# A change to a kernel

A Trainium2 kernel in raw Bass for eight cores. Each change is traced through the code before it is run; then its result is given, and at the end why.

## The inputs

From the reference program:

~~~python
kernel_name = 'mk_recurrent_d1_jaxref_2048_b49f12'
def setup_inputs(seed: int = 0):
    np.random.seed(seed)
    _w = jnp.asarray
    def _L0_attn_setup():
        import jax, jax.numpy as jnp
        import numpy as np
        Q_HEADS = 32
        KV_HEADS = 8
        HEAD_DIM = 64
        D_MODEL = 2048
        BATCH = 1
        SEQ = 2048
        def _alibi_bias(n, g, dtype):
            pos = jnp.arange(n)
            rel = -jnp.abs(pos[None, :] - pos[:, None]).astype(dtype)
            slopes = 2.0 ** (-jnp.arange(g, dtype=dtype) / g)
            return slopes[None, :, None, None, None] * rel[None, None, None]
        key = jax.random.key(seed)
        ks = jax.random.split(key, 6)
        s = 0.02
        return {'hidden_states': jax.random.normal(ks[0], (BATCH, SEQ, D_MODEL), jnp.float32), 'Wq': jax.random.normal(ks[1], (D_MODEL, D_MODEL), jnp.float32) * s, 'bq': jnp.zeros((D_MODEL,), jnp.float32), 'Wk': jax.random.normal(ks[2], (HEAD_DIM * KV_HEADS, D_MODEL), jnp.float32) * s, 'bk': jnp.zeros((HEAD_DIM * KV_HEADS,), jnp.float32), 'Wv': jax.random.normal(ks[3], (HEAD_DIM * KV_HEADS, D_MODEL), jnp.float32) * s, 'bv': jnp.zeros((HEAD_DIM * KV_HEADS,), jnp.float32), 'Wo': jax.random.normal(ks[4], (D_MODEL, D_MODEL), jnp.float32) * s}
    _L0_attn_in = _L0_attn_setup()
    def _L0_ffn_setup():
        import jax, jax.numpy as jnp
        import numpy as np
        from jax import lax
        TOP_K = 2
        NORM_TOPK = True
        W_SCALE = 0.02
        key = jax.random.key(seed)
        k1, k2, k3, k4 = jax.random.split(key, 4)
        B, S, D = (4, 2048, 2048)
        E, H = (8, 1408)
        x = jax.random.normal(k1, (B, S, D), dtype=jnp.float32)
        gate_up_proj = jax.random.normal(k2, (E, 2 * H, D), dtype=jnp.float32) * W_SCALE
        down_proj = jax.random.normal(k3, (E, D, H), dtype=jnp.float32) * W_SCALE
        router_w = jax.random.normal(k4, (E, D), dtype=jnp.float32) * W_SCALE
        return {'x': x, 'gate_up_proj': gate_up_proj, 'down_proj': down_proj, 'router_w': router_w}
    _L0_ffn_in = _L0_ffn_setup()
    _d = {
        "L0_attn_hidden_states": _L0_attn_in["hidden_states"],
        "L0_attn_Wq": _L0_attn_in["Wq"],
        "L0_attn_bq": _L0_attn_in["bq"],
        "L0_attn_Wk": _L0_attn_in["Wk"],
        "L0_attn_bk": _L0_attn_in["bk"],
        "L0_attn_Wv": _L0_attn_in["Wv"],
        "L0_attn_bv": _L0_attn_in["bv"],
        "L0_attn_Wo": _L0_attn_in["Wo"],
        "L0_ffn_gate_up_proj": _L0_ffn_in["gate_up_proj"],
        "L0_ffn_down_proj": _L0_ffn_in["down_proj"],
        "L0_ffn_router_w": _L0_ffn_in["router_w"],
    }
    _x0 = _d["L0_attn_hidden_states"]
    _d["L0_attn_hidden_states"] = jax.random.normal(jax.random.fold_in(jax.random.key(seed), 1), (4, 4096, 2048), dtype=_x0.dtype)
    del _x0
    return _d
~~~

## The kernel

This version passes the check below. Parts that the changes do not touch are left out, as marked.

~~~python
import contextlib
import numpy as np
import concourse.bass as bass
import concourse.mybir as mybir
from concourse.bass_utils import run_bass_kernel_spmd
F32 = mybir.dt.float32
BF16 = mybir.dt.bfloat16
I32 = mybir.dt.int32
AF = mybir.ActivationFunctionType
ALU = mybir.AluOpType
AX = mybir.AxisListType.X
D = 2048
S = 4096
NB = 4
OWN = 2048
NTOK = 2304
NT = NTOK // 128
NG = 4
NE = 8
NH = 1408
EPS = 1e-5
BIGC = 65536.0
SLOPES = [2.0 ** (-g / NG) for g in range(NG)]
WIN = [104, 124, 148, 176]
TABW = 128 + 2 * max(WIN)
NSLOT = 64
NUNIT = 4 * NSLOT
LEAD = 5
LAG = 3
NEB = 4
NBLK = 23
NSUB = 2 * NBLK
C_IDX, C_IDXB, C_KT, C_LT = 0, 128, 256, 320
C_BC = 384
C_OFG = C_BC + NBLK * 8
C_P = C_OFG + 22
C_TOK = C_P + 1
C_TRI = C_TOK + 16
NRC = C_TRI + 128
def unit_of(i):
    s = i // 4
    o = s // 4
    return o, s % 4, i % 4, o // 4, o % 4
def pieces(g, c, u):
    w = WIN[g]
    q0, q1 = max(0, 128 * u - w), min(512, 128 * u + 128 + w)
    out = [(4 * c + u, q0, q1 - q0, 0)]
    rel, e0, e1 = [(-1, 0, w), (-2, 0, w - 128), (5, 640 - w, 512), (4, 512 - w, 512)][u]
    if e1 > e0 and 4 * c + rel >= 0:
        out.append((4 * c + rel, e0, e1 - e0, q1 - q0))
    return out
def pv_parts(g, c, u):
    out, w = [], WIN[g]
    front = min(512, 128 * u + w) if u else 0
    for kb, q0, n, col in pieces(g, c, u):
        cut = min(max(front, q0), q0 + n)
        for a, b in ((q0, cut), (cut, q0 + n)):
            if b > a:
                out.append([kb, a, b - a, col + a - q0, u == 0 and not out, False])
        front = max(front, q0 + n)
    out[-1][5] = u == 3
    return out
def columns(g, c, u):
    return sum(p[2] for p in pieces(g, c, u))
def build_program():
    nc = bass.Bass("TRN2", target_bir_lowering=False)
    X = nc.dram_tensor("X", [NTOK, D], F32, kind="ExternalInput").ap()
    WQ = nc.dram_tensor("WQ", [16, 128, 16, 128], F32, kind="ExternalInput").ap()
    WK = nc.dram_tensor("WK", [4, 128, 16, 128], F32, kind="ExternalInput").ap()
    WV = nc.dram_tensor("WV", [128, 16, 512], F32, kind="ExternalInput").ap()
    WO = nc.dram_tensor("WO", [4, 128, 16, 512], F32, kind="ExternalInput").ap()
    BQ = nc.dram_tensor("BQ", [128, 16], F32, kind="ExternalInput").ap()
    BK = nc.dram_tensor("BK", [128, 4], F32, kind="ExternalInput").ap()
    BV = nc.dram_tensor("BV", [128, 512], F32, kind="ExternalInput").ap()
    GUP = nc.dram_tensor("GUP", [NE * 22 * 128, 2048], F32, kind="ExternalInput").ap()
    DWN = nc.dram_tensor("DWN", [NE * 11 * 128, 2048], F32, kind="ExternalInput").ap()
    RC = nc.dram_tensor("RC", [128, NRC], F32, kind="ExternalInput").ap()
    RTR = nc.dram_tensor("RTR", [128, 16, 8], F32, kind="ExternalInput").ap()
    EYE = nc.dram_tensor("EYE", [128, 128], F32, kind="ExternalInput").ap()
    TAB = nc.dram_tensor("TAB", [NG, 128, 4, TABW], F32, kind="ExternalInput").ap()
    OUT = nc.dram_tensor("OUT", [OWN, D], F32, kind="ExternalOutput").ap()
    XN = nc.dram_tensor("XN", [OWN, D], BF16, kind="Internal").ap()
    TOK = nc.dram_tensor("TOK", [NSUB * 128, 1], I32, kind="Internal").ap()
    YD = nc.dram_tensor("YD", [NSUB * 128, D], F32, kind="Internal").ap()
    SPS = nc.dram_tensor("SPS", [16, 128, D], BF16, kind="Internal").ap()
    es = contextlib.ExitStack()
    with es:
        sem = lambda name: es.enter_context(nc.semaphore(name))
        sems = lambda name, n: [sem(f"{name}{i}") for i in range(n)]
        alloc = lambda st: (lambda name, shape, dt: st.enter_context(nc.sbuf_tensor(name, shape, dt)))
        sConst, sEye, sRtr = sem("sConst"), sem("sEye"), sem("sRtr")
        sX = sems("sX", 3)
        sOne = sem("sOne")
        sVar = sem("sVar")
        sStd = sem("sStd")
# ... lines 96 to 105 left out
        sKs = sem("sKs")
        sKn = sem("sKn")
        sKr = sem("sKr")
        sVc = sem("sVc")
        sWq = sems("sWq", 2)
        sQ = sem("sQ")
        sQe = sem("sQe")
        sQs = sem("sQs")
        sQn = sem("sQn")
        sQr = sem("sQr")
        sNegc = sem("sNegc")
        sTab = sems("sTab", 2)
        sSc = sem("sSc")
        sEx = sem("sEx")
        sMv = sem("sMv")
        sPv = sem("sPv")
        sHs = sem("sHs")
        sLn = sem("sLn")
        sRz = sem("sRz")
        sAo = sem("sAo")
        sWO = sems("sWO", 2)
        sO = sem("sO")
# ... lines 128 to 158 left out
        sSB = sems("sSB", 2)
        sCm = sem("sCm")
        sGb = sem("sGb")
        sOut = sem("sOut")
        sOS = sems("sOS", 2)
        sBar = sem("sBar")
        sbuf = alloc(es)
        eye = sbuf("eye", [128, 128], BF16)
        eyef = sbuf("eyef", [8, 8], F32)
        halfones = sbuf("halfones", [128, 2, 128], BF16)
        bq8 = sbuf("bq8", [128, 16], F32)
        bk_sb = sbuf("bk_sb", [128, 4], F32)
        negc = sbuf("negc", [128, NSLOT], F32)
        hc = sbuf("hc", [128, NSLOT], F32)
        hs = sbuf("hs", [128, NSLOT], F32)
        qm = sbuf("qm", [128, NSLOT, 2], F32)
        kq = sbuf("kq", [128, 4, 5, 2], F32)
        kmx = sbuf("kmx", [128, 4, 2], F32)
        kmh = sbuf("kmh", [128, 4, 2], F32)
        gd = sbuf("gd", [128, 6, 4, 2], F32)
        rtr = sbuf("rtr", [128, 16, 8], BF16)
        L = sbuf("L", [128, 16, 8], F32)
        tokz = sbuf("tokz", [NSUB, 128], I32)
        tokid = sbuf("tokid", [128, 16], I32)
        w12 = sbuf("w12", [128, 2, 16], F32)
        slot_i = sbuf("slot_i", [128, 2, 16], I32)
        toki = sbuf("toki", [128, NSUB], I32)
        ig = sbuf("ig", [128, NBLK, 22], I32)
        idw = sbuf("idw", [128, NBLK, 11], I32)
        pp = [es.enter_context(nc.psum_tensor(f"pp{i}", [128, 2, 512], F32)) for i in range(4)]
        es1 = contextlib.ExitStack()
# ... lines 190 to 192 left out
        wq = sbuf1("wq", [128, 2, 16, 128], BF16)
        sq = sbuf1("sq", [128, 2, 512], BF16)
        es2 = contextlib.ExitStack()
        sbuf2 = alloc(es2)
# ... lines 197 to 219 left out
        eb = sbuf1("eb", [128, NEB, 2, TABW], BF16)
        rz = sbuf1("rz", [128, 512], F32)
# ... lines 222 to 230 left out
        aoT = qT
# ... lines 232 to 255 left out
        bank = lambda i: pp[i // 2][:, i % 2, :]
# ... lines 257 to 260 left out
        chunk_n = lambda g: 128 * len(chunk_tiles[g])
        xt_chunk = lambda g, k: xnT[:, k, g * 512:g * 512 + 512] if g < 4 else nxT[:, k, :]
        def xt_tile(T):
            return xnT[:, :, T * 128:(T + 1) * 128] if T < 16 else nxT[:, :, (T - 16) * 128:(T - 15) * 128]
        def barrier(e, n):
            e.nop().then_inc(sBar, 1)
            e.wait_ge(sBar, 5 * n)
        def sp_program(e):
            def load(T):
                if T >= 3:
                    e.wait_ge(sXn, T - 2)
                e.dma_start(out=xbuf[:, T % 3, :], in_=X[T * 128:(T + 1) * 128, :]).then_inc(sX[T % 3], 16)
# ... lines 273 to 292 left out
            e.dma_start(out=toki[:], in_=TOK.rearrange("(j p) o -> p (j o)", p=128),
                        allow_slow_non_contiguous=True).then_inc(sTi, 16)
            for i in range(64):
                n, m = i // 16, i % 16
# ... lines 297 to 314 left out
        def sp_moe(e):
            for b in range(NBLK):
                for j in range(2):
                    e.wait_ge(sYe, b * 8 + j * 4 + 4)
                    r0 = (2 * b + j) * 128
                    e.dma_start(out=YD[r0:r0 + 128, :], in_=yb[:, j, :]).then_inc(sYs[j], 16)
            e.wait_ge(sYs[0], 16 * NBLK)
            e.wait_ge(sYs[1], 16 * NBLK)
        def sp_out(e, i):
            e.wait_ge(sOut, i + 1)
            e.dma_start(out=OUT[i * 128:(i + 1) * 128, :], in_=outb[:, i % 2, :]).then_inc(sOS[i % 2], 16)
        def pool_program(e):
# ... lines 327 to 334 left out
            e.wait_ge(sVe, NT)
            e.wait_ge(sKr, 20)
            e.wait_ge(sLc, 4)
            e.wait_ge(sXS[0], 96)
# ... lines 339 to 344 left out
            for c in range(2):
                for i in range(16):
                    e.indirect_dma_start(
                        out=TOK, out_offset=bass.IndirectOffsetOnAxis(ap=slot_i[:, c, i:i + 1], axis=0),
                        in_=tokid[:, i:i + 1], in_offset=None).then_inc(sSc2, 16)
            for o in range(2, 16):
                e.wait_ge(sQ, 4 * (o - 1))
                e.dma_start(out=wq[:, o % 2, :, :], in_=WQ[o]).then_inc(sWq[o % 2], 16)
                if o in (7, 11):
                    g = (o + 1) // 4
                    e.wait_ge(sMv, 64 * (g - 1))
                    e.dma_start(out=tab[:, g % 2, :, :], in_=TAB[g]).then_inc(sTab[g % 2], 16)
            e.wait_ge(sQ, NSLOT)
            for n in range(2):
                e.dma_start(out=woT[:, n, :, :], in_=WO[n]).then_inc(sWO[n], 16)
# ... lines 360 to 362 left out
            e.wait_ge(sIdx, 1)
            e.wait_ge(sAo, NSLOT)
            pool_tokens(e, 0)
            pool_gates(e, 0, last_gup)
# ... lines 367 to 382 left out
        def pool_tokens(e, b):
            for j in range(2):
                e.indirect_dma_start(out=xg[:, j, :], out_offset=None, in_=XN,
                                     in_offset=bass.IndirectOffsetOnAxis(ap=toki[:, 2 * b + j:2 * b + j + 1], axis=0)
                                     ).then_inc(sXg, 16)
        def pool_gates(e, b, last_gup):
            for hg in range(11):
                if b:
                    e.wait_ge(sGU, (b - 1) * 11 + hg + 1)
                for hf in range(2):
                    c = 2 * hg + hf
                    e.indirect_dma_start(
                        out=gupw[:, hg, hf * 2048:(hf + 1) * 2048], out_offset=None, in_=GUP,
                        in_offset=bass.IndirectOffsetOnAxis(ap=ig[:, b, c:c + 1], axis=0),
                        bounds_check=last_gup, oob_is_err=False).then_inc(sGW[hg], 16)
        def pool_moe(e, last_gup, last_dwn):
            for b in range(NBLK):
# ... lines 400 to 404 left out
                for k in range(11):
                    if b and k == 0:
                        e.wait_ge(sDn, 8 * b)
                    e.indirect_dma_start(
                        out=dwnw[:, k, :], out_offset=None, in_=DWN,
                        in_offset=bass.IndirectOffsetOnAxis(ap=idw[:, b, k:k + 1], axis=0),
                        bounds_check=last_dwn, oob_is_err=False).then_inc(sDW[k], 16)
        def pe_transpose_tile(e, T):
            e.wait_ge(sXn, T + 1)
            for hf in range(2):
                j = 2 * T + hf
                if j >= 2:
                    e.wait_ge(sTe, j - 1)
                for kk in range(8):
                    k = hf * 8 + kk
                    mm = e.transpose(bankh(j % 2)[:, kk * 128:(kk + 1) * 128],
                                     xnb[:, T % 3, k * 128:(k + 1) * 128], eye[:])
                mm.then_inc(sTp, 1)
        def pe_v(e, T):
            if T == 0:
                e.wait_ge(sWv, 64)
            e.wait_ge(sTe, 2 * T + 2)
            if T >= 2:
                e.wait_ge(sVe, T - 1)
            if T % 4 == 0 and 1 <= T // 4 <= 4:
                e.wait_ge(sLe, T // 4)
            if T % 4 == 1 and 1 <= T // 4 <= 4:
                e.wait_ge(sLc, T // 4)
            xt = xt_tile(T)
            for k in range(16):
                mm = e.matmul(bank(2 + T % 2), xt[:, k, :], wv[:, k, :], start=(k == 0), stop=(k == 15))
            mm.then_inc(sV, 1)
        def pe_k(e, g, m):
            j = 4 * g + m
            if g == 0:
                e.wait_ge(sWk[m], 16)
            if j >= 2:
                e.wait_ge(sKe, j - 1)
            for k in range(16):
                mm = e.matmul(bank(4 + m % 2)[:, 0:chunk_n(g)], wk[:, m, k, :], xt_chunk(g, k),
                              start=(k == 0), stop=(k == 15))
            mm.then_inc(sK, 1)
        def pe_knorm(e, g, m):
            j = 4 * g + m
            e.wait_ge(sKs, j + 1)
            if j:
                e.wait_ge(sKr, j)
            n = chunk_n(g)
            e.matmul(bank(6)[:, 0:n], halfones[:, 0, :], sq[:, j % 2, 0:n], start=True, stop=True)
            e.matmul(bank(7)[:, 0:n], halfones[:, 1, :], sq[:, j % 2, 0:n], start=True, stop=True).then_inc(sKn, 1)
        def pe_logits(e, g):
            e.wait_ge(sVe, 4 * g + 3)
            if g == 0:
                e.wait_ge(sRtr, 16)
            for k in range(16):
                mm = e.matmul(bank(2)[0:8, :], rtr[:, k, :], xnT[:, k, g * 512:(g + 1) * 512],
                              start=(k == 0), stop=(k == 15))
            mm.then_inc(sLg, 1)
        def pe_logits_turn(e, g):
            e.wait_ge(sLe, g + 1)
            e.wait_ge(sVe, 4 * g + 4)
            for i in range(4):
                mm = e.transpose(bank(3)[:, i * 8:(i + 1) * 8], lgf[0:8, i * 128:(i + 1) * 128], eyef[0:8, 0:8])
            mm.then_inc(sLt, 1)
        def pe_ranks(e):
            e.wait_ge(sRm, 1)
            rk = bank(0)[:, 0:128].rearrange("p (i x) -> p i x", i=16)
            e.matmul(rk, trib[:], mskb[:], start=True, stop=False)
            for j in range(15):
                e.matmul(rk[:, j + 1:16, :], oneb[:], mskb[:, j, :].unsqueeze(1).to_broadcast([128, 15 - j, 8]),
                         start=False, stop=(j == 14))
            for i in range(16):
                mm = e.matmul(bank(1)[:, 0:8], oneb[:], mskb[:, i, :], start=(i == 0), stop=(i == 15))
            mm.then_inc(sRk, 1)
        def pe_q(e, s, k0, k1):
            o, c = s // 4, s % 4
            if k0 == 0:
                if c == 0:
                    e.wait_ge(sWq[o % 2], 16 * (o // 2 + 1))
                if s:
                    e.wait_ge(sQr, s)
                else:
                    e.wait_ge(sKr, 20)
            for k in range(k0, k1):
                mm = e.matmul(bank(6), wq[:, o % 2, k, :], xnT[:, k, c * 512:(c + 1) * 512],
                              start=(k == 0), stop=(k == 15))
            if k1 == 16:
                mm.then_inc(sQ, 1)
        def pe_qnorm(e, s):
            e.wait_ge(sQs, s + 1)
            e.matmul(bank(6), halfones[:, 0, :], sq[:, s % 2, :], start=True, stop=True)
            e.matmul(bank(7), halfones[:, 1, :], sq[:, s % 2, :], start=True, stop=True).then_inc(sQn, 1)
        def pe_scores(e, i):
            o, c, u, g, pr = unit_of(i)
            if i >= 2:
                e.wait_ge(sEx, i - 1)
            if u == 0:
                e.wait_ge(sQe, i // 4 + 1)
            for kb, q0, n, col in pieces(g, c, u):
                for hh in range(2):
                    r = slice(64 * hh, 64 * hh + 64)
                    mm = e.matmul(pp[i % 2][:, hh, col:col + n], kT[r, pr, kb * 128:(kb + 1) * 128],
                                  qT[r, o, c * 512 + q0:c * 512 + q0 + n], start=True, stop=True)
            mm.then_inc(sSc, 1)
        def pe_pv(e, i):
            o, c, u, g, pr = unit_of(i)
            e.wait_ge(sMv, i + 1)
            if u == 0 and i:
                e.wait_ge(sAo, i // 4)
            for kb, q0, n, col, first, last in pv_parts(g, c, u):
                for hh in range(2):
                    mm = e.matmul(pp[2][:, hh, q0:q0 + n],
                                  v[:, kb, pr, hh:hh + 2, :].rearrange("p a b -> p (a b)"),
                                  eb[:, i % NEB, hh, col:col + n], start=first, stop=last)
            mm.then_inc(sPv, 1)
        def pe_program(e):
            e.wait_ge(sEye, 16)
            pe_transpose_tile(e, 0)
            e.wait_ge(sOne, 1)
            e.wait_ge(sConst, 64)
            for g in range(5):
                for T in chunk_tiles[g]:
                    if T + 1 < NT:
                        pe_transpose_tile(e, T + 1)
                    pe_v(e, T)
                pe_k(e, g, 0)
                pe_k(e, g, 1)
                pe_knorm(e, g, 0)
                pe_k(e, g, 2)
                pe_knorm(e, g, 1)
                if g < 4:
                    pe_logits(e, g)
                pe_k(e, g, 3)
                pe_knorm(e, g, 2)
                if g < 4:
                    pe_logits_turn(e, g)
                pe_knorm(e, g, 3)
            for s in range(LEAD):
                pe_q(e, s, 0, 16)
                if s == 1:
                    pe_ranks(e)
                if s + 1 < LEAD:
                    pe_qnorm(e, s)
            e.wait_ge(sSlot, 1)
            for i in range(NUNIT + LAG):
                s, u = i // 4, i % 4
                if i < NUNIT:
                    pe_scores(e, i)
                if u == 1 and s + LEAD - 1 < NSLOT:
                    pe_qnorm(e, s + LEAD - 1)
                if s + LEAD < NSLOT:
                    if u == 2:
                        pe_q(e, s + LEAD, 0, 4)
                    if u == 3:
                        pe_q(e, s + LEAD, 4, 16)
                if i >= LAG:
                    pe_pv(e, i - LAG)
            e.wait_ge(sAo, NSLOT)
            for i in range(64):
                n, m = i // 16, i % 16
                if m == 0:
                    e.wait_ge(sWO[n % 2], 16 * (n // 2 + 1))
                if i >= 4:
                    e.wait_ge(sOe, i - 3)
                for t in range(16):
                    mm = e.matmul(bank(i % 4), aoT[:, t, m * 128:(m + 1) * 128], woT[:, n % 2, t, :],
                                  start=(t == 0), stop=(t == 15))
                mm.then_inc(sO, 1)
            barrier(e, 1)
            pe_moe(e)
        def pe_tokens(e, b):
            e.wait_ge(sXg, 32 * (b + 1))
            for q in range(4):
                tb = b * 4 + q
                if tb >= 2:
                    e.wait_ge(sTc, tb - 1)
                for kk in range(4):
                    for j in range(2):
                        k = q * 4 + kk
                        mm = e.transpose(bankh(6 + tb % 2)[:, kk * 256 + j * 128:kk * 256 + j * 128 + 128],
                                         xg[:, j, k * 128:(k + 1) * 128], eye[:])
                mm.then_inc(sTb, 1)
        def pe_moe(e):
            pe_tokens(e, 0)
            for b in range(NBLK):
                e.wait_ge(sTc, 4 * (b + 1))
                for hg in range(11):
# ... lines 592 to 595 left out
                    for k in range(16):
                        e.matmul(bank(gi % 3)[:, 0:256], gupw[:, hg, k * 256:k * 256 + 128], xTb[:, k, :],
                                 start=(k == 0), stop=False)
                        mm = e.matmul(bank(gi % 3)[:, 256:512], gupw[:, hg, k * 256 + 128:k * 256 + 256], xTb[:, k, :],
                                      start=False, stop=(k == 15))
                    mm.then_inc(sGU, 1)
                if b + 1 < NBLK:
                    pe_tokens(e, b + 1)
                e.wait_ge(sHe, 11 * (b + 1))
                for j in range(2):
                    for n in range(4):
# ... lines 607 to 609 left out
                        for k in range(11):
                            if j == 0 and n == 0:
                                e.wait_ge(sDW[k], 16 * (b + 1))
                            mm = e.matmul(bank(3 + d % 3), he[:, k, j * 128:(j + 1) * 128],
                                          dwnw[:, k, n * 512:(n + 1) * 512], start=(k == 0), stop=(k == 10))
                        mm.then_inc(sDn, 1)
        def act_std(e, T):
            e.wait_ge(sVar, T + 1)
            e.activation(stat[:, T, 2:3], stat[:, T, 1:2], AF.Sqrt).then_inc(sStd, 1)
        def act_turned(e, T):
            xt = xt_tile(T)
            for hf in range(2):
                j = 2 * T + hf
                e.wait_ge(sTp, j + 1)
                e.activation(xt[:, hf * 8:hf * 8 + 8, :],
                             bankh(j % 2).rearrange("p (a b) -> p a b", a=8), AF.Identity).then_inc(sTe, 1)
        def act_exp(e, i):
            o, c, u, g, pr = unit_of(i)
            n = columns(g, c, u)
            e.wait_ge(sSc, i + 1)
            if i >= NEB:
                e.wait_ge(sPv, i - NEB + 1)
            if i % 16 == 0:
                e.wait_ge(sNegc, o + 1)
                e.activation(hs[:, 4 * o:4 * o + 4], hc[:, 4 * o:4 * o + 4], AF.Exp).then_inc(sHs, 1)
            e.activation(eb[:, i % NEB, :, 0:n], pp[i % 2][:, :, 0:n], AF.Exp,
                         bias=negc[:, i // 4:i // 4 + 1]).then_inc(sEx, 1)
        def act_recip(e, s):
            e.wait_ge(sPv, 4 * s + 4)
            e.wait_ge(sHs, s // 4 + 1)
            if s:
                e.wait_ge(sAo, s)
            e.activation(rz[0:64, :], pp[2][64:128, 0, :], AF.Ln, scale=hs[64:128, s:s + 1])
            e.activation(rz[64:128, :], pp[2][0:64, 1, :], AF.Ln, scale=hs[0:64, s:s + 1]).then_inc(sLn, 1)
            e.wait_ge(sLn, s + 1)
            e.activation(rz[:], rz[:], AF.Exp, bias=hc[:, s:s + 1], scale=-1.0).then_inc(sRz, 1)
        def act_program(e):
            for T in range(3):
                act_std(e, T)
            act_turned(e, 0)
            e.wait_ge(sConst, 64)
            for g in range(5):
                n = chunk_n(g)
                for T in chunk_tiles[g]:
                    if T + 1 < NT:
                        act_turned(e, T + 1)
                    if T + 3 < NT:
                        act_std(e, T + 3)
                for m in range(4):
                    j = 4 * g + m
                    kd = kT[:, m, g * 512:g * 512 + n]
                    e.wait_ge(sK, j + 1)
                    e.activation(kd, bank(4 + m % 2)[:, 0:n], AF.Identity, bias=bk_sb[:, m:m + 1]).then_inc(sKe, 1)
                    e.wait_ge(sKe, j + 1)
                    if j >= 2:
                        e.wait_ge(sKn, j - 1)
                    e.activation(sq[:, j % 2, 0:n], kd, AF.Square).then_inc(sKs, 1)
            e.wait_ge(sGp, 1)
            e.activation(w12[:, 0, :], rv[:, 6, :], AF.Sigmoid).then_inc(sSg, 1)
            for i in range(NUNIT + LAG):
                s, u = i // 4, i % 4
                if i < NUNIT:
                    act_exp(e, i)
                if u == 2 and s:
                    act_recip(e, s - 1)
            for i in range(64):
                e.wait_ge(sO, i + 1)
                if i >= 8:
                    e.wait_ge(sSm[i % 8], 16 * (i // 8))
                e.activation(sm[:, i % 8, :], bank(i % 4), AF.Identity).then_inc(sOe, 1)
            barrier(e, 1)
            for b in range(NBLK):
                for hg in range(11):
                    gi = b * 11 + hg
                    e.wait_ge(sGU, gi + 1)
                    if gi >= 2:
                        e.wait_ge(sHe, gi - 1)
                    e.activation(silu_t[:, gi % 2, :], bank(gi % 3)[:, 0:256], AF.Silu).then_inc(sSi, 1)
                for j in range(2):
                    for n in range(4):
                        d = b * 8 + j * 4 + n
                        e.wait_ge(sDn, d + 1)
                        if b and n == 0:
                            e.wait_ge(sYs[j], 16 * b)
                        e.activation(yb[:, j, n * 512:(n + 1) * 512], bank(3 + d % 3), AF.Identity).then_inc(sYe, 1)
            for i in range(16):
                e.wait_ge(sCm, i + 1)
                e.activation(gbuf[:, i % 2, :], gbuf[:, i % 2, :], AF.Silu).then_inc(sGb, 1)
        chain = [0]
        def link(e, ins):
            ins.then_inc(sVc, 1)
            chain[0] += 1
            e.wait_ge(sVc, chain[0])
        def dve_stats(e, T):
            e.wait_ge(sX[T % 3], 16 * (T // 3 + 1))
            for i in range(4):
                bn = e.bn_stats(st6[:, T % 2, i, :], xbuf[:, T % 3, i * 512:(i + 1) * 512])
            link(e, bn)
            link(e, e.bn_aggr(stat[:, T, 0:2], st6[:, T % 2].rearrange("p a b -> p (a b)")))
            e.tensor_scalar(stat[:, T, 1:2], stat[:, T, 1:2], EPS, None, ALU.add).then_inc(sVar, 1)
        def dve_norm(e, T):
            e.wait_ge(sStd, T + 1)
            link(e, e.reciprocal(stat[:, T, 3:4], stat[:, T, 2:3]))
            link(e, e.scalar_tensor_tensor(stat[:, T, 4:5], stat[:, T, 0:1], -1.0, stat[:, T, 3:4],
                                           ALU.mult, ALU.mult))
            if T >= 3:
                e.wait_ge(sTp, 2 * (T - 2))
                e.wait_ge(sXS[T % 3], 16 * (T // 3))
            e.tensor_scalar(xnb[:, T % 3, :], xbuf[:, T % 3, :], stat[:, T, 3:4], stat[:, T, 4:5],
                            ALU.mult, ALU.add).then_inc(sXn, 1)
        def dve_v(e, T):
            e.wait_ge(sV, T + 1)
            e.tensor_tensor(v[:, T, :, 0:3:2, :], bank(2 + T % 2).rearrange("p (a c b) -> p a c b", a=4, c=2),
                            bvb[:].rearrange("p (a c b) -> p a c b", a=4, c=2), ALU.add).then_inc(sVe, 1)
        def dve_kmax(e, g, m):
            e.wait_ge(sKn, 4 * g + m + 1)
            e.tensor_reduce(kq[:, m, g, :], pp[3][:, :, 0:chunk_n(g)], axis=AX, op=ALU.max).then_inc(sKr, 1)
        def dve_q(e, s):
            o, c = s // 4, s % 4
            dst = qT[:, o, c * 512:(c + 1) * 512]
            e.wait_ge(sQ, s + 1)
            if s == 0:
                e.wait_ge(sOne, 2)
                e.wait_ge(sXS[0], 96)
                e.wait_ge(sXS[1], 80)
                e.wait_ge(sXS[2], 80)
            e.tensor_scalar(dst, bank(6), 0.125, bq8[:, o:o + 1], ALU.mult, ALU.add).then_inc(sQe, 1)
            e.wait_ge(sQe, s + 1)
            if s >= 2:
                e.wait_ge(sQn, s - 1)
            else:
                e.wait_ge(sKn, 20)
            e.tensor_tensor(sq[:, s % 2, :], dst, dst, ALU.mult).then_inc(sQs, 1)
        def dve_qmax(e, s):
            e.wait_ge(sQn, s + 1)
            e.tensor_reduce(qm[:, s, :], pp[3][:], axis=AX, op=ALU.max).then_inc(sQr, 1)
            if s % 4 == 3:
                e.wait_ge(sQr, s + 1)
                dve_guard(e, s // 4)
        def dve_guard(e, o):
            pr = o % 4
            qv = qm[:, 4 * o:4 * o + 4, :]
            km = kmx[:, pr, :].unsqueeze(1).to_broadcast([128, 4, 2])
            kh = kmh[:, pr, :].unsqueeze(1).to_broadcast([128, 4, 2])
            G = lambda i: gd[:, i, :, :]
            e.tensor_tensor(G(0), qv, km, ALU.mult)
            link(e, e.scalar_tensor_tensor(G(1), qv, 4.0, kh, ALU.mult, ALU.add))
            link(e, e.reciprocal(G(2), G(1)))
            link(e, e.tensor_tensor(G(3), G(0), G(2), ALU.mult))
            link(e, e.tensor_tensor(G(4), G(1), G(3), ALU.add))
            link(e, e.reciprocal(G(2), G(4)))
            link(e, e.tensor_tensor(G(3), G(0), G(2), ALU.mult))
            link(e, e.scalar_tensor_tensor(G(5), G(4), 0.25, G(3), ALU.mult, ALU.add))
            link(e, e.tensor_reduce(gd[:, 1, :, 0:1].rearrange("p a o -> p (a o)"), G(5), axis=AX, op=ALU.max))
            e.tensor_scalar(hc[:, 4 * o:4 * o + 4], gd[:, 1, :, 0:1].rearrange("p a o -> p (a o)"), 0.5, None,
                            ALU.mult)
            e.tensor_scalar(negc[:, 4 * o:4 * o + 4], gd[:, 1, :, 0:1].rearrange("p a o -> p (a o)"), -1.0, None,
                            ALU.mult).then_inc(sNegc, 1)
        def dve_mult(e, i):
            o, c, u, g, pr = unit_of(i)
            n = columns(g, c, u)
            if i % 64 == 0:
                e.wait_ge(sTab[g % 2], 16 * (g // 2 + 1))
            e.wait_ge(sEx, i + 1)
            e.tensor_tensor(eb[:, i % NEB, :, 0:n], eb[:, i % NEB, :, 0:n],
                            tab[:, g % 2, u, 0:n].unsqueeze(1).to_broadcast([128, 2, n]), ALU.mult).then_inc(sMv, 1)
        def dve_finish(e, s):
            o, c = s // 4, s % 4
            cols = slice(c * 512, (c + 1) * 512)
            e.wait_ge(sRz, s + 1)
            e.tensor_tensor(aoT[0:64, o, cols], pp[2][0:64, 0, :], rz[0:64, :], ALU.mult)
            e.tensor_tensor(aoT[64:128, o, cols], pp[2][64:128, 1, :], rz[64:128, :],
                            ALU.mult).then_inc(sAo, 1)
        def bc(ap2):
            return ap2.unsqueeze(2).to_broadcast([128, 16, 8])
        def dve_choices(e):
            idx, idxb = rc3(C_IDX), rc3(C_IDXB)
            e.wait_ge(sRC, 16)
            e.memset(oneb[:], 1.0)
            e.tensor_copy(tokid[:], rc[:, C_TOK:C_TOK + 16])
            e.tensor_copy(trib[:], rc[:, C_TRI:C_TRI + 128])
            e.wait_ge(sLc, 4)
            link(e, e.tensor_reduce(rv[:, 0, :], L[:], axis=AX, op=ALU.max))
            link(e, e.tensor_tensor(ra[:], L[:], bc(rv[:, 0, :]), ALU.is_equal))
            link(e, e.scalar_tensor_tensor(rb[:], ra[:], -BIGC, idxb, ALU.mult, ALU.add))
            link(e, e.tensor_reduce(rv[:, 1, :], rb[:], axis=AX, op=ALU.min))
            link(e, e.tensor_tensor(oh1[:], idx, bc(rv[:, 1, :]), ALU.is_equal))
            link(e, e.scalar_tensor_tensor(rb[:], oh1[:], -BIGC, L[:], ALU.mult, ALU.add))
            link(e, e.tensor_reduce(rv[:, 2, :], rb[:], axis=AX, op=ALU.max))
            link(e, e.tensor_tensor(ra[:], rb[:], bc(rv[:, 2, :]), ALU.is_equal))
            link(e, e.scalar_tensor_tensor(rb[:], ra[:], -BIGC, idxb, ALU.mult, ALU.add))
            link(e, e.tensor_reduce(rv[:, 3, :], rb[:], axis=AX, op=ALU.min))
            link(e, e.tensor_tensor(oh2[:], idx, bc(rv[:, 3, :]), ALU.is_equal))
            e.tensor_tensor(mskb[:], oh1[:], oh2[:], ALU.add).then_inc(sRm, 1)
            e.tensor_tensor(rv[:, 6, :], rv[:, 0, :], rv[:, 2, :], ALU.subtract).then_inc(sGp, 1)
        def dve_slots(e):
            e.wait_ge(sRk, 1)
            link(e, e.tensor_copy(nbs[:, 0, :], bank(1)[:, 0:8]))
            link(e, e.tensor_tensor(nbx[:], nbs[:, 0, :].unsqueeze(2).to_broadcast([128, 8, 8]), rc8(C_KT), ALU.is_ge))
            link(e, e.tensor_reduce(nbs[:, 1, :], nbx[:], axis=AX, op=ALU.add))
# ... lines 810 to 831 left out
            e.tensor_tensor(idw[:], beb[:, 3, :].unsqueeze(2).to_broadcast([128, NBLK, 11]),
                            rc[:, C_OFG:C_OFG + 11].unsqueeze(1).to_broadcast([128, NBLK, 11]), ALU.add).then_inc(sIdx, 1)
            e.wait_ge(sSg, 1)
            link(e, e.tensor_scalar(w12[:, 1, :], w12[:, 0, :], -1.0, 1.0, ALU.mult, ALU.add))
        def dve_moe(e):
            for b in range(NBLK):
                if b == 0:
                    dve_tokens(e, 0)
                for hg in range(11):
                    gi = b * 11 + hg
                    e.wait_ge(sSi, gi + 1)
                    e.tensor_tensor(he[:, hg, :], silu_t[:, gi % 2, :], bank(gi % 3)[:, 256:512],
                                    ALU.mult).then_inc(sHe, 1)
                if b + 1 < NBLK:
                    dve_tokens(e, b + 1)
        def dve_tokens(e, b):
            for q in range(4):
                tb = b * 4 + q
                e.wait_ge(sTb, tb + 1)
                e.tensor_copy(xTb[:, q * 4:q * 4 + 4, :].rearrange("p a b -> p (a b)"),
                              bankh(6 + tb % 2)).then_inc(sTc, 1)
        def dve_join(e, i):
            e.wait_ge(sY1[i % 2], 16 * (i // 2 + 1))
            if i >= 2:
                e.wait_ge(sOut, i - 1)
            link(e, e.tensor_scalar(gbuf[:, i % 2, :], y1[:, i % 2, :], w12[:, 0, i:i + 1], None, ALU.mult))
            e.wait_ge(sY2[i % 2], 16 * (i // 2 + 1))
            e.scalar_tensor_tensor(gbuf[:, i % 2, :], y2[:, i % 2, :], w12[:, 1, i:i + 1], gbuf[:, i % 2, :],
                                   ALU.mult, ALU.add).then_inc(sCm, 1)
        def dve_finish_rows(e, i):
            e.wait_ge(sXL[i % 2], 16 * (i // 2 + 1))
            e.wait_ge(sSB[i % 2], 16 * (i // 2 + 1))
            e.wait_ge(sGb, i + 1)
            link(e, e.tensor_tensor(gbuf[:, i % 2, :], gbuf[:, i % 2, :], sob[:, i % 2, :], ALU.mult))
            e.tensor_tensor(outb[:, i % 2, :], outb[:, i % 2, :], gbuf[:, i % 2, :], ALU.add).then_inc(sOut, 1)
        def dve_program(e):
            chain[0] = 0
            e.memset(tokz[:], 0).then_inc(sTz0, 1)
            e.memset(halfones[:], 0.0)
            link(e, e.memset(v[:, :, :, 1, :], 1.0))
            e.memset(halfones[0:64, 0, :], 1.0)
            e.memset(halfones[64:128, 1, :], 1.0).then_inc(sOne, 1)
            for T in range(3):
                dve_stats(e, T)
            dve_norm(e, 0)
            dve_norm(e, 1)
            e.wait_ge(sConst, 64)
            e.tensor_scalar(bq8[:], bq8[:], 0.125, None, ALU.mult).then_inc(sOne, 1)
            for g in range(5):
                for T in chunk_tiles[g]:
                    if T + 3 < NT:
# ... lines 883 to 888 left out
                if g < 4:
                    e.wait_ge(sLg, g + 1)
                    e.tensor_copy(lgf[:], bank(2)[0:8, :]).then_inc(sLe, 1)
                dve_kmax(e, g, 2)
                if g < 4:
                    e.wait_ge(sLt, g + 1)
                    e.tensor_copy(L[:, g * 4:g * 4 + 4, :],
                                  bank(3)[:, 0:32].rearrange("p (i x) -> p i x", i=4)).then_inc(sLc, 1)
                dve_kmax(e, g, 3)
            e.wait_ge(sKr, 20)
            link(e, e.tensor_reduce(kmx[:], kq[:].rearrange("p m g h -> p m h g"), axis=AX, op=ALU.max))
            link(e, e.tensor_scalar(kmh[:], kmx[:], 0.0625, 1e-20, ALU.mult, ALU.add))
            dve_choices(e)
            dve_q(e, 0)
            dve_qmax(e, 0)
            dve_slots(e)
            for s in range(1, LEAD - 1):
                dve_q(e, s)
                dve_qmax(e, s)
            for i in range(NUNIT + LAG):
                s, u = i // 4, i % 4
                if u == 0 and s + LEAD - 1 < NSLOT:
                    dve_q(e, s + LEAD - 1)
                if u == 1 and s + LEAD - 1 < NSLOT:
                    dve_qmax(e, s + LEAD - 1)
                if i < NUNIT:
                    dve_mult(e, i)
                if u == 2 and s:
                    dve_finish(e, s - 1)
            barrier(e, 1)
            dve_moe(e)
            dve_join(e, 0)
            for i in range(16):
                if i + 1 < 16:
                    dve_join(e, i + 1)
                dve_finish_rows(e, i)
        block = es.enter_context(nc.Block())
        block.sync(sp_program)
        block.gpsimd(pool_program)
        block.tensor(pe_program)
        block.scalar(act_program)
        block.vector(dve_program)
    return nc
_CACHE = {}
def router_constants():
    p = np.arange(128, dtype=np.float32)[:, None]
    row = lambda a: np.broadcast_to(np.asarray(a, np.float32).reshape(1, -1), (128, np.size(a)))
    e8 = np.arange(8)
    return np.ascontiguousarray(np.concatenate([
        row(np.tile(e8, 16)), row(np.tile(e8, 16) + BIGC),
        row(np.tile(np.arange(8) * 256 + 0.5, 8)), row(e8[None, :] < e8[:, None]),
        row(np.repeat(np.arange(NBLK), 8)), row(np.arange(22) * 128), p,
        np.arange(16, dtype=np.float32)[None, :] * 128 + p,
        (p < np.arange(128, dtype=np.float32)[None, :]).astype(np.float32)], axis=1).astype(np.float32))
def _packs(inp):
    f32 = np.float32
# ... lines 945 to 959 left out
    for o in range(16):
        g, pr = o // 4, o % 4
        A = 8 * pr + g
# ... lines 963 to 987 left out
    return dict(RC=router_constants(), WQ=WQp, WK=WKp, WV=WVp, WO=WOp, BQ=BQp, BK=BKp, BV=BVp,
                GUP=GUPp, DWN=DWNp, RTR=RTRp, EYE=EYEp, TAB=TABp)
def make_in_maps(inp):
    x = np.asarray(inp["L0_attn_hidden_states"], np.float32)
    shared = _packs(inp)
    in_maps = []
    for c in range(8):
        b, h = c // 2, c % 2
        m = dict(shared)
        m["X"] = np.ascontiguousarray(x[b, :NTOK] if h == 0 else x[b, ::-1][:NTOK])
        in_maps.append(m)
    return in_maps
def kernel(**inp):
    if "nc" not in _CACHE:
        _CACHE["nc"] = build_program()
    nc = _CACHE["nc"]
    in_maps = make_in_maps(inp)
    res = run_bass_kernel_spmd(nc, in_maps, core_ids=list(range(8)))
    out = np.empty((NB, S, D), np.float32)
    for c in range(8):
        b, h = c // 2, c % 2
        got = res.results[c]["OUT"]
        out[b, h * OWN:(h + 1) * OWN] = got if h == 0 else got[::-1]
    return out
~~~

## The check

Each version is built for the chip and then run in the instruction-level simulator with its race detector on. The run must end, and the outputs must be finite and agree with the reference within bounds. A version can fail by a data race, a semaphore race, a deadlock, NaN or inf, wrong values, a read of memory that it has not written, or a refusal by the build. The simulator fills memory that was never written with NaN and refuses most reads of bytes that still belong to an earlier tile.

## Change 1, to the kernel above

~~~diff
--- before.py
+++ after.py
@@ -25,7 +25,7 @@
 TABW = 128 + 2 * max(WIN)
 NSLOT = 64
 NUNIT = 4 * NSLOT
-LEAD = 5
+LEAD = 6
 LAG = 3
 NEB = 4
 NBLK = 23
@@ -113,6 +113,8 @@
         sQs = sem("sQs")
         sQn = sem("sQn")
         sQr = sem("sQr")
+        sKb = sem("sKb")
+        sQb = sem("sQb")
         sNegc = sem("sNegc")
         sTab = sems("sTab", 2)
         sSc = sem("sSc")
@@ -165,17 +167,19 @@
         sbuf = alloc(es)
         eye = sbuf("eye", [128, 128], BF16)
         eyef = sbuf("eyef", [8, 8], F32)
-        halfones = sbuf("halfones", [128, 2, 128], BF16)
+        halfones = sbuf("halfones", [128, 128], BF16)
+        pick = sbuf("pick", [128, 2, 128], F32)
         bq8 = sbuf("bq8", [128, 16], F32)
         bk_sb = sbuf("bk_sb", [128, 4], F32)
         negc = sbuf("negc", [128, NSLOT], F32)
         hc = sbuf("hc", [128, NSLOT], F32)
         hs = sbuf("hs", [128, NSLOT], F32)
-        qm = sbuf("qm", [128, NSLOT, 2], F32)
-        kq = sbuf("kq", [128, 4, 5, 2], F32)
-        kmx = sbuf("kmx", [128, 4, 2], F32)
-        kmh = sbuf("kmh", [128, 4, 2], F32)
-        gd = sbuf("gd", [128, 6, 4, 2], F32)
+        qm = sbuf("qm", [128, NSLOT], F32)
+        kq = sbuf("kq", [128, 4, 5], F32)
+        km1 = sbuf("km1", [128, 4], F32)
+        kmx = sbuf("kmx", [128, 2, 4], F32)
+        kmh = sbuf("kmh", [128, 2, 4], F32)
+        gd = sbuf("gd", [128, 6, 2, 4], F32)
         rtr = sbuf("rtr", [128, 16, 8], BF16)
         L = sbuf("L", [128, 16, 8], F32)
         tokz = sbuf("tokz", [NSUB, 128], I32)
@@ -450,8 +454,10 @@
             if j:
                 e.wait_ge(sKr, j)
             n = chunk_n(g)
-            e.matmul(bank(6)[:, 0:n], halfones[:, 0, :], sq[:, j % 2, 0:n], start=True, stop=True)
-            e.matmul(bank(7)[:, 0:n], halfones[:, 1, :], sq[:, j % 2, 0:n], start=True, stop=True).then_inc(sKn, 1)
+            e.matmul(bank(7)[:, 0:n], halfones[:], sq[:, j % 2, 0:n], start=True, stop=True).then_inc(sKn, 1)
+        def pe_spread(e, src):
+            e.matmul(bank(7)[:, 0:4], pick[:, 0, :], src, start=True, stop=False)
+            return e.matmul(bank(7)[:, 4:8], pick[:, 1, :], src, start=False, stop=True)
         def pe_logits(e, g):
             e.wait_ge(sVe, 4 * g + 3)
             if g == 0:
@@ -482,9 +488,7 @@
                 if c == 0:
                     e.wait_ge(sWq[o % 2], 16 * (o // 2 + 1))
                 if s:
-                    e.wait_ge(sQr, s)
-                else:
-                    e.wait_ge(sKr, 20)
+                    e.wait_ge(sQe, s)
             for k in range(k0, k1):
                 mm = e.matmul(bank(6), wq[:, o % 2, k, :], xnT[:, k, c * 512:(c + 1) * 512],
                               start=(k == 0), stop=(k == 15))
@@ -492,8 +496,16 @@
                 mm.then_inc(sQ, 1)
         def pe_qnorm(e, s):
             e.wait_ge(sQs, s + 1)
-            e.matmul(bank(6), halfones[:, 0, :], sq[:, s % 2, :], start=True, stop=True)
-            e.matmul(bank(7), halfones[:, 1, :], sq[:, s % 2, :], start=True, stop=True).then_inc(sQn, 1)
+            if s == 0:
+                e.wait_ge(sOne, 3)
+            elif s % 4 == 0:
+                e.wait_ge(sNegc, s // 4)
+            else:
+                e.wait_ge(sQr, s)
+            e.matmul(bank(7), halfones[:], sq[:, s % 2, :], start=True, stop=True).then_inc(sQn, 1)
+        def pe_bound(e, o):
+            e.wait_ge(sQr, 4 * o + 4)
+            pe_spread(e, qm[:, 4 * o:4 * o + 4]).then_inc(sQb, 1)
         def pe_scores(e, i):
             o, c, u, g, pr = unit_of(i)
             if i >= 2:
@@ -513,8 +525,10 @@
                 e.wait_ge(sAo, i // 4)
             for kb, q0, n, col, first, last in pv_parts(g, c, u):
                 for hh in range(2):
-                    mm = e.matmul(pp[2][:, hh, q0:q0 + n],
-                                  v[:, kb, pr, hh:hh + 2, :].rearrange("p a b -> p (a b)"),
+                    e.matmul(pp[2][64 * hh:64 * hh + 64, 0, q0:q0 + n], v[:, kb, pr, 2 * hh, :],
+                             eb[:, i % NEB, hh, col:col + n], start=first, stop=last)
+                for hh in range(2):
+                    mm = e.matmul(pp[2][64 * hh:64 * hh + 64, 1, q0:q0 + n], v[:, kb, pr, 1, :],
                                   eb[:, i % NEB, hh, col:col + n], start=first, stop=last)
             mm.then_inc(sPv, 1)
         def pe_program(e):
@@ -539,12 +553,16 @@
                 if g < 4:
                     pe_logits_turn(e, g)
                 pe_knorm(e, g, 3)
+            e.wait_ge(sKr, 21)
+            pe_spread(e, km1[:]).then_inc(sKb, 1)
             for s in range(LEAD):
                 pe_q(e, s, 0, 16)
                 if s == 1:
                     pe_ranks(e)
-                if s + 1 < LEAD:
-                    pe_qnorm(e, s)
+                if s:
+                    pe_qnorm(e, s - 1)
+                if s == 4:
+                    pe_bound(e, 0)
             e.wait_ge(sSlot, 1)
             for i in range(NUNIT + LAG):
                 s, u = i // 4, i % 4
@@ -552,6 +570,8 @@
                     pe_scores(e, i)
                 if u == 1 and s + LEAD - 1 < NSLOT:
                     pe_qnorm(e, s + LEAD - 1)
+                if u == 2 and s % 4 == 2 and s + LEAD - 1 < NSLOT:
+                    pe_bound(e, (s + LEAD - 1) // 4)
                 if s + LEAD < NSLOT:
                     if u == 2:
                         pe_q(e, s + LEAD, 0, 4)
@@ -639,8 +659,7 @@
             e.wait_ge(sHs, s // 4 + 1)
             if s:
                 e.wait_ge(sAo, s)
-            e.activation(rz[0:64, :], pp[2][64:128, 0, :], AF.Ln, scale=hs[64:128, s:s + 1])
-            e.activation(rz[64:128, :], pp[2][0:64, 1, :], AF.Ln, scale=hs[0:64, s:s + 1]).then_inc(sLn, 1)
+            e.activation(rz[:], pp[2][:, 1, :], AF.Ln, scale=hs[:, s:s + 1]).then_inc(sLn, 1)
             e.wait_ge(sLn, s + 1)
             e.activation(rz[:], rz[:], AF.Exp, bias=hc[:, s:s + 1], scale=-1.0).then_inc(sRz, 1)
         def act_program(e):
@@ -723,7 +742,7 @@
                             bvb[:].rearrange("p (a c b) -> p a c b", a=4, c=2), ALU.add).then_inc(sVe, 1)
         def dve_kmax(e, g, m):
             e.wait_ge(sKn, 4 * g + m + 1)
-            e.tensor_reduce(kq[:, m, g, :], pp[3][:, :, 0:chunk_n(g)], axis=AX, op=ALU.max).then_inc(sKr, 1)
+            e.tensor_reduce(kq[:, m, g:g + 1], bank(7)[:, 0:chunk_n(g)], axis=AX, op=ALU.max).then_inc(sKr, 1)
         def dve_q(e, s):
             o, c = s // 4, s % 4
             dst = qT[:, o, c * 512:(c + 1) * 512]
@@ -742,15 +761,13 @@
             e.tensor_tensor(sq[:, s % 2, :], dst, dst, ALU.mult).then_inc(sQs, 1)
         def dve_qmax(e, s):
             e.wait_ge(sQn, s + 1)
-            e.tensor_reduce(qm[:, s, :], pp[3][:], axis=AX, op=ALU.max).then_inc(sQr, 1)
-            if s % 4 == 3:
-                e.wait_ge(sQr, s + 1)
-                dve_guard(e, s // 4)
+            e.tensor_reduce(qm[:, s:s + 1], bank(7), axis=AX, op=ALU.max).then_inc(sQr, 1)
         def dve_guard(e, o):
             pr = o % 4
-            qv = qm[:, 4 * o:4 * o + 4, :]
-            km = kmx[:, pr, :].unsqueeze(1).to_broadcast([128, 4, 2])
-            kh = kmh[:, pr, :].unsqueeze(1).to_broadcast([128, 4, 2])
+            e.wait_ge(sQb, o + 1)
+            qv = bank(7)[:, 0:8].rearrange("p (h c) -> p h c", h=2)
+            km = kmx[:, :, pr:pr + 1].to_broadcast([128, 2, 4])
+            kh = kmh[:, :, pr:pr + 1].to_broadcast([128, 2, 4])
             G = lambda i: gd[:, i, :, :]
             e.tensor_tensor(G(0), qv, km, ALU.mult)
             link(e, e.scalar_tensor_tensor(G(1), qv, 4.0, kh, ALU.mult, ALU.add))
@@ -760,11 +777,9 @@
             link(e, e.reciprocal(G(2), G(4)))
             link(e, e.tensor_tensor(G(3), G(0), G(2), ALU.mult))
             link(e, e.scalar_tensor_tensor(G(5), G(4), 0.25, G(3), ALU.mult, ALU.add))
-            link(e, e.tensor_reduce(gd[:, 1, :, 0:1].rearrange("p a o -> p (a o)"), G(5), axis=AX, op=ALU.max))
-            e.tensor_scalar(hc[:, 4 * o:4 * o + 4], gd[:, 1, :, 0:1].rearrange("p a o -> p (a o)"), 0.5, None,
-                            ALU.mult)
-            e.tensor_scalar(negc[:, 4 * o:4 * o + 4], gd[:, 1, :, 0:1].rearrange("p a o -> p (a o)"), -1.0, None,
-                            ALU.mult).then_inc(sNegc, 1)
+            link(e, e.tensor_tensor(gd[:, 1, 0, :], gd[:, 5, 0, :], gd[:, 5, 1, :], ALU.max))
+            e.tensor_scalar(hc[:, 4 * o:4 * o + 4], gd[:, 1, 0, :], 0.5, None, ALU.mult)
+            e.tensor_scalar(negc[:, 4 * o:4 * o + 4], gd[:, 1, 0, :], -1.0, None, ALU.mult).then_inc(sNegc, 1)
         def dve_mult(e, i):
             o, c, u, g, pr = unit_of(i)
             n = columns(g, c, u)
@@ -777,9 +792,7 @@
             o, c = s // 4, s % 4
             cols = slice(c * 512, (c + 1) * 512)
             e.wait_ge(sRz, s + 1)
-            e.tensor_tensor(aoT[0:64, o, cols], pp[2][0:64, 0, :], rz[0:64, :], ALU.mult)
-            e.tensor_tensor(aoT[64:128, o, cols], pp[2][64:128, 1, :], rz[64:128, :],
-                            ALU.mult).then_inc(sAo, 1)
+            e.tensor_tensor(aoT[:, o, cols], pp[2][:, 0, :], rz[:], ALU.mult).then_inc(sAo, 1)
         def bc(ap2):
             return ap2.unsqueeze(2).to_broadcast([128, 16, 8])
         def dve_choices(e):
@@ -868,9 +881,12 @@
             chain[0] = 0
             e.memset(tokz[:], 0).then_inc(sTz0, 1)
             e.memset(halfones[:], 0.0)
+            e.memset(pick[:], 0.0)
             link(e, e.memset(v[:, :, :, 1, :], 1.0))
-            e.memset(halfones[0:64, 0, :], 1.0)
-            e.memset(halfones[64:128, 1, :], 1.0).then_inc(sOne, 1)
+            e.memset(pick[0:1, 0, :], 1.0)
+            e.memset(pick[64:65, 1, :], 1.0)
+            e.memset(halfones[0:64, 0:64], 1.0)
+            e.memset(halfones[64:128, 64:128], 1.0).then_inc(sOne, 1)
             for T in range(3):
                 dve_stats(e, T)
             dve_norm(e, 0)
@@ -896,8 +912,10 @@
                                   bank(3)[:, 0:32].rearrange("p (i x) -> p i x", i=4)).then_inc(sLc, 1)
                 dve_kmax(e, g, 3)
             e.wait_ge(sKr, 20)
-            link(e, e.tensor_reduce(kmx[:], kq[:].rearrange("p m g h -> p m h g"), axis=AX, op=ALU.max))
-            link(e, e.tensor_scalar(kmh[:], kmx[:], 0.0625, 1e-20, ALU.mult, ALU.add))
+            e.tensor_reduce(km1[:], kq[:], axis=AX, op=ALU.max).then_inc(sKr, 1)
+            e.wait_ge(sKb, 1)
+            link(e, e.tensor_copy(kmx[:], bank(7)[:, 0:8].rearrange("p (h c) -> p h c", h=2)))
+            e.tensor_scalar(kmh[:], kmx[:], 0.0625, 1e-20, ALU.mult, ALU.add).then_inc(sOne, 1)
             dve_choices(e)
             dve_q(e, 0)
             dve_qmax(e, 0)
@@ -905,6 +923,8 @@
             for s in range(1, LEAD - 1):
                 dve_q(e, s)
                 dve_qmax(e, s)
+                if s == 3:
+                    dve_guard(e, 0)
             for i in range(NUNIT + LAG):
                 s, u = i // 4, i % 4
                 if u == 0 and s + LEAD - 1 < NSLOT:
@@ -915,6 +935,8 @@
                     dve_mult(e, i)
                 if u == 2 and s:
                     dve_finish(e, s - 1)
+                if u == 3 and s % 4 == 2 and s + LEAD - 1 < NSLOT:
+                    dve_guard(e, (s + LEAD - 1) // 4)
             barrier(e, 1)
             dve_moe(e)
             dve_join(e, 0)
~~~

### Trace

1. The hunks:
   - LEAD 5→6; semaphores sKb and sQb added.
   - Buffers: halfones becomes one [128,128]; pick [128,2,128] F32 and km1 are new; qm, kq, kmx, kmh and gd change shape.
   - pe_knorm uses bank 7 only; pe_spread is new.
   - pe_q waits sQe; pe_qnorm uses bank 7 with three kinds of wait; pe_bound is new.
   - pe_pv issues four 64-column matmuls into pp[2] (banks 4, 5).
   - PE prologue and main loop place the spread and the bounds.
   - act_recip and dve_finish work on whole tiles.
   - dve_kmax, dve_qmax and dve_guard read bank 7.
   - Memsets; the km1/kmx/kmh block; guard placement in dve_program.

2. Space. pick adds 1024 B per partition, km1 16 B; halfones gives back 256, qm 256, kq 80. Growth is about 450 B. The total cannot be formed because allocations are left out.

3. Memsets. `e.memset(pick[:], 0.0)` and the halfones zeroing come before the linked v memset; the partial ones follow it. Is the second write ordered after the first? The link waits for a DVE instruction issued after both zeroings, so yes. The last memset increments sOne to 1 and PE does `e.wait_ge(sOne, 1)` before any use. Starts at partitions 0 and 64 are quadrant starts.

4. K norms. The block-diagonal halfones gives rows 0–63 the sum of head 0 and rows 64–127 that of head 1. dve_kmax writes `kq[:, m, g:g+1]` for m 0..3, g 0..4, so all 20 columns exist. PE's next write to bank 7 waits sKr j, so the reader has finished. Bank 6 is no longer touched here.

5. Spread of km1. DVE waits sKr 20, reduces kq to km1 and makes sKr 21. PE waits 21, then writes bank 7 columns 0:4 with start=True and 4:8 with start=False. Does the second accumulate onto norms? The Trainium skill's PSUM page says a first matmul clears the bits of the whole bank over the quadrants written, and a later one overwrites where bits are clear. Columns 4:8 are therefore overwritten. Stationary and moving operands are both F32. The result is row 0 in columns 0:4 and row 64 in 4:8, on every partition; other rows are finite and multiply zero. DVE waits sKb 1, copies as (h c) into kmx [128,2,4], links, and writes kmh.

6. sOne is now 1, 2 (bq8), 3 (kmh), all from DVE in order. dve_q(0) needs 2, which bq8 provides; pe_qnorm(0) needs 3, which also says that the linked copy has left bank 7. Could a different increment meet a wait? One engine issues all three in sequence and earlier waits lie on lower counts, so not. kmh's later read in dve_guard is behind sQn, which PE raises only after sOne 3.

7. pe_q and bank 6. pe_q(s) overwrites bank 6 after sQe s, raised by the DVE instruction reading slot s−1 from it. qnorm no longer uses bank 6, so dropping sQr loses nothing. For s=0 no wait on bank 6 is needed, since knorm left it; PE has passed sKr 21 anyway.

8. Bank 7 in the q stage. qnorm(1) waits sQr 1, qnorm(2) 2, qnorm(3) 3. pe_bound(0) waits sQr 4, after qmax(3). qnorm(4) waits sNegc 1, the end of guard 0. Does sNegc prove both PSUM reads by the guard ended? G(0) and G(1) are the readers; the link on G(1) and all later links come before the negc write. Later: bound(1) waits sQr 8, qnorm(8) waits sNegc 2; bound(15) waits 64 at s=58. No overwrite precedes its reader.

9. Prologue for deadlock. PE: q0, q1 (sQe 1), ranks, qnorm0, q2, qnorm1, q3, qnorm2, q4 (sQe 4), qnorm3, bound0, q5 (sQe 5), qnorm4. DVE: q0, qmax0, slots, q1, qmax1, q2, qmax2, q3, qmax3, guard0, q4, qmax4. qmax0 needs qnorm0, which follows ranks; ranks need sRm from dve_choices, already issued. guard0 needs bound0, before which PE needs only dve_q(3) and qmax3. q4 on PE was issued before bound0, so DVE's q4 finds sQ 5. qmax4 needs qnorm4, behind pe_q(5), which needs dve_q(4). All advances.

10. Main loop, first trips. DVE i=0 runs dve_q(5) with sQ 6 and sQn 4, both from the prologue. PE i=1 qnorm(5) needs sQs 6 and sQr 5; DVE i=1 qmax(5) precedes mult(1). PE i=2,3 makes q(6), needed by DVE at i=4. PE at i=5 needs dve_q(6), behind mult(3), which needs exp(3) and scores(3): issued.

11. A bound trip, i=10 (s=2). PE bound(1) waits sQr 8, from DVE i=9. DVE there is behind mult(8), exp(8), which needs sPv 5, from pv(4) at PE i=7. Then pv(7) at i=10 needs sMv 8; recip(1) needs sPv 8; finish(1) follows; pv(8) at i=11 needs sAo 2. guard(1) at DVE i=11 needs sQb 2, already sent. PE i=13 qnorm(8) needs dve_q(8) at DVE i=12 and sNegc 2. ACT's exp at i=16 needs sNegc 2. The last guard is at i=235 of 259, before exp(240) needs sNegc 16.

12. Gates elsewhere. dve_q(s) for s≥2 waits sQn s−1, so sq's slot is free. Pool's tab load at o=7 waits sMv 64 (slot 16); wq[8] is wanted by pe_q at slot 32, issued near loop s=26, so it does not close a cycle. The o=11 load waits 128 (slot 32), wq[12] is wanted near s=42.

13. Guard arithmetic. qv is [128,2,4], km and kh broadcast `pr:pr+1` to [128,2,4]. Each instruction takes at most one PSUM tensor. The max over heads is now a tensor_tensor of gd[:,5,0,:] and gd[:,5,1,:], [128,4], linked; G(1)'s last reader G(4) was linked before the overwrite. hc precedes negc on the in-order engine, so sNegc covers both. Values are the same on all partitions, as before.

14. pe_pv. dve_v stores head 0 at index 0, head 1 at 2, ones at 1. Head hh goes to partitions 64·hh of bank 4, ones to the same partitions of bank 5. Do the second half's start bits wipe the first half's? The zero region is bank × quadrants written, so partitions 0–63 and 64–127 are separate, and banks 4 and 5 too. Each of the four groups gets start once, in the first part of u=0, before any start=False piece; later columns overwrite on clear bits, then add. Output starts 0 and 64 with M=64 are legal column tiles. Column tiles may share a bank at once.

15. Readers. act_recip reads bank 5 for all partitions, with the denominators now beside their head; hs[:, s] is uniform. dve_finish multiplies bank 4 by rz and writes all partitions of the slot's columns of aoT, head order unchanged. sPv and sAo gates still bracket both banks.

16. Weighing: counts, banks and shapes hold on every path traced. The riskiest access is the reuse of bank 7 after a guard, closed by `e.wait_ge(sNegc, s // 4)`; next is the split start in pe_pv, closed by the per-quadrant zero region. The forecast is a pass, with residual doubt over SBUF and lines not shown.

Verdict before the run: it passes the check (chance of passing: 84 in 100).

### Result

The version passed the check. It also gave the right result on a Trainium2 chip.

## Why change 1 passed

A near version failed with a data race:

~~~text
PsumBankConflict: PSUM bank conflict (core 0): PE WRITE(pp3) and the earlier PE WRITE(pp3) both use PSUM bank 7, partitions 0-31, and nothing orders them: the earlier instruction is PE instruction #997 and engine PE is only synchronized with PE instructions through #996. PSUM collision: two Tensor Engine matmuls from different row tiles (stationary operands at SBUF partitions 0 and 64, tiling mode 32x128) write the same PSUM bank quadrant (partitions 0-127 and 0-127) without ordering. The PE array runs different row tiles of one tiling mode concurrently; on trn2 this is NRT error 1004 (PSUM_COLLISION) at 4 or more fp32 columns per matmul and silently wrong sums at 1-2 columns.
[cut]
~~~

From that version to this one:

~~~diff
--- before.py
+++ after.py
@@ -169,5 +169,5 @@
         eyef = sbuf("eyef", [8, 8], F32)
         halfones = sbuf("halfones", [128, 128], BF16)
-        onesf = sbuf("onesf", [128, 128], F32)
+        pick = sbuf("pick", [128, 2, 128], F32)
         bq8 = sbuf("bq8", [128, 16], F32)
         bk_sb = sbuf("bk_sb", [128, 4], F32)
@@ -457,6 +457,6 @@
             e.matmul(bank(7)[:, 0:n], halfones[:], sq[:, j % 2, 0:n], start=True, stop=True).then_inc(sKn, 1)
         def pe_spread(e, src):
-            e.matmul(bank(7)[:, 0:4], onesf[0:1, :], src[0:1, :], start=True, stop=False)
-            return e.matmul(bank(7)[:, 4:8], onesf[64:65, :], src[64:65, :], start=False, stop=True)
+            e.matmul(bank(7)[:, 0:4], pick[:, 0, :], src, start=True, stop=False)
+            return e.matmul(bank(7)[:, 4:8], pick[:, 1, :], src, start=False, stop=True)
         def pe_logits(e, g):
             e.wait_ge(sVe, 4 * g + 3)
@@ -882,6 +882,8 @@
             e.memset(tokz[:], 0).then_inc(sTz0, 1)
             e.memset(halfones[:], 0.0)
+            e.memset(pick[:], 0.0)
             link(e, e.memset(v[:, :, :, 1, :], 1.0))
-            e.memset(onesf[:], 1.0)
+            e.memset(pick[0:1, 0, :], 1.0)
+            e.memset(pick[64:65, 1, :], 1.0)
             e.memset(halfones[0:64, 0:64], 1.0)
             e.memset(halfones[64:128, 64:128], 1.0).then_inc(sOne, 1)
~~~

The weak place is `pe_spread`: two matmuls in a row write bank 7, columns 0:4 and 4:8, on all 128 partitions, with no wait between them. They are kept right by `e.matmul(bank(7)[:, 0:4], pick[:, 0, :], src, ...)` and its twin. Both take all 128 partitions of `pick` and `src`, so both use the whole row extent and neither is a separate row tile. The zeros in `pick` select row 0 or row 64.

The near version selected by slicing: `onesf[0:1, :]` and `onesf[64:65, :]`. The message reports stationary operands at partitions 0 and 64, tiling mode 32x128, both writing bank 7, unordered. The message does not name the function, but in the printed code only the two `pe_spread` matmuls write bank 7 from one-row operands at those partitions. The count agrees: before the first `pe_spread` PE issues 288 transposes of tiles, 288 matmuls for V, 320 for K, 20 for the K norms, 64 for the logits and 16 logit transposes, 996 in all, so #997 is the first `pe_spread` matmul.

The deciding rule is in the message and agrees with the Trainium skill's PSUM page: different row tiles may not write one bank and quadrant at once, even from one engine. At four columns each the message gives error 1004. That near version on a chip: not run.

Elsewhere, `pe_pv` uses full-height operands and separates its outputs by column tile, which may share a bank.

The trace in hindsight. The forecast was right. Step 5 came nearest to the deciding place: it settled the written bits, the F32 operands and the zero rows of `pick`, but never asked which row tile the two matmuls use. Step 16 named the bank 7 reuse after a guard as riskiest; `e.wait_ge(sNegc, s // 4)` does close that one, but the near version shows the exposed point was inside `pe_spread`. Step 14 rightly cleared the two column tiles.

Step 2 rested on left-out allocations; the result settles that the space fits, and that the lines not shown did not break it.

To carry over. When two unordered matmuls of one tiling mode write the same PSUM bank and quadrants, check that their stationary operands do not sit in different row tiles. Selecting rows by zeros in a full-height operand avoids the collision that one-row slices at partitions 0 and 64 cause.
